# A change to a kernel

A Trainium2 kernel in raw Bass. Each change is traced through the code before it is run; then its result is given, and at the end why.

## The inputs

From the reference program:

~~~python
kernel_name = 'mk_gnn_ffn_d2_gnn_r8_1fa3ff'
~~~

The reference program's inputs, by name, type and shape:

~~~text
x: float32 [3750, 512]
src: int32 [60000]
dst: int32 [60000]
edge_type_8: int32 [60000]
edge_weight: float32 [60000]
L0_gnn_Wfc: float32 [8, 64, 512]
L0_gnn_Wa: float32 [8, 128]
L0_gnn_w1: float32 [256, 512]
L0_gnn_b1: float32 [256]
L0_gnn_w2: float32 [512, 256]
L0_gnn_b2: float32 [512]
L0_gnn_ln_g: float32 [512]
L0_gnn_ln_b: float32 [512]
L0_ffn_gate_weight: float32 [512, 16]
L0_ffn_w1: float32 [16, 512, 512]
L0_ffn_b1: float32 [16, 512]
L0_ffn_w2: float32 [16, 512, 512]
L0_ffn_b2: float32 [16, 512]
L1_gnn_W: float32 [512, 512]
L1_gnn_a_src: float32 [8, 64]
L1_gnn_a_dst: float32 [8, 64]
L1_gnn_et_emb: float32 [8, 8]
L1_gnn_ln_gamma: float32 [512]
L1_gnn_ln_beta: float32 [512]
L1_ffn_Wr: float32 [8, 512]
L1_ffn_br: float32 [8]
L1_ffn_W1: float32 [8, 512, 256]
L1_ffn_b1: float32 [8, 256]
L1_ffn_W2: float32 [8, 256, 512]
L1_ffn_b2: float32 [8, 512]
~~~

## The kernel

This version passes the check below. Parts that the changes do not touch are left out, as marked.

~~~python
from contextlib import ExitStack
import concourse.bass as bass
from concourse import mybir
F32 = mybir.dt.float32
BF16 = mybir.dt.bfloat16
I32 = mybir.dt.int32
ALU = mybir.AluOpType
ACT = mybir.ActivationFunctionType
AX = mybir.AxisListType.X
P = 128
N = 3750
D = 512
KC = D // P
NT = -(-N // P)
NPAD = NT * P
H, DH = 8, 64
E = 60000
CH = 16
GE = 256
J = GE // P
GC = 15
CL = GC * GE
EPAD = CH * CL
NG = EPAD // GE
NGR = -(-E // GE)
GS = 3
NB_PE = GC - GS
PHASES = 2
WIDE_PICK = 2 * GE
PB = NB_PE * GE // (PHASES * WIDE_PICK)
SR = PB * WIDE_PICK
PICKS = PHASES * CH * PB
SBT = 6
LEAD = 4
# ... lines 35 to 42 stand in the diff
PICKS_BEFORE = (1, 0)
STEPS_AT = (18, 21, 25, 27, 29, 33)
PEN_PARTS = 4
BOUNDS_AT = tuple(range(35, 35 + 3 * 4 * PEN_PARTS, 3))
SPREADS_AT = tuple(range(2, 18, 2))
MODS_AT = tuple(m + 2 for m in SPREADS_AT)
UNITS_TO = ((10, 33, 47, 69, 83), (9, 37, 51, 76, 90))
OH = 4
HT = NT // 2
STEPS = NGR + NT - 1
OPEN = 4
SCALE_BLOCK = 16
SCALE_RING = 64
SLOTS = 8
LOOK = NT - SLOTS
RING = LOOK + 5
WIDE = RING + 7
WIDE_FROM = 128
WIDE_GROUP = 104
HD = D // 2
GP = NG // 2
WORD = 256
PAD_DST = NPAD - 1
EPS = 1e-5
BIG = 1.0e30
TB = 3
NB = NT // TB
BT = TB * P
DFF0 = 256
E0 = 16
CAP = N // E0 * 2
Q0 = 4
PQ = CAP // Q0
E1, DFF1 = 8, 256
F1 = DFF1 // P
MT = (2 * N + E1 * (P - 1)) // P
NEVER = 9999.0
assert PB * PHASES * WIDE_PICK + GS * GE == CL and all(len(a) == GC + GS for a in TURNS_AT) and PB * PHASES <= 6 and HT * H <= P and HT * 2 == NT
assert NT % TB == 0 and MT % TB == 0 and NGR < WORD and GP <= P and J == 2 and PQ * Q0 == CAP and NG >= NGR and P * CH * GC * J == EPAD
class Chain:
    def __init__(self, eng, sem):
        self.eng, self.sem, self.base, self.k, self.i, self.per = eng, sem, 0, 0, None, 0
    def enter(self, i, per):
        self.base, self.k, self.i, self.per = self.base + self.k, 0, i, per
    def leave(self, rounds):
        assert self.k == self.per, (self.k, self.per)
        self.base, self.k, self.i = self.base + rounds * self.per, 0, None
    def __call__(self, ins):
        self.k += 1
        ins.then_inc(self.sem, 1)
        if self.i is None:
            self.eng.wait_ge(self.sem, self.base + self.k)
        else:
            self.eng.wait_ge(self.sem, self.i * self.per + (self.base + self.k))
def wait_here(eng, sem, value, passed):
    eng.wait_ge(sem, value)
    eng.sem_inc(passed, 1)
def bcast_last(ap, n):
    return ap.unsqueeze(len(ap.shape)).to_broadcast([*ap.shape, n])
class Core:
    pass
def setup(k):
    nc = k.nc
    with ExitStack() as ctx:
        sem = lambda n: nc.alloc_semaphore(name="setup_" + n)
        sb = lambda n, s, d: ctx.enter_context(nc.sbuf_tensor("setup_" + n, s, d))
        consts_ready, chain_sem, pool_chain = sem("consts_ready"), sem("chain"), sem("pool_chain")
        gate_i = sb("gate_i", [P, 1], I32)
        pmod_i = sb("pmod_i", [P, 2], I32)
        pmod = sb("pmod", [P, 2], F32)
        q7 = sb("q7", [P, P], F32)
        spread_at = sb("spread_at", [P, HT * H + P], F32)
        shifts = sb("shifts", [P, 30], I32)
        one_i = sb("one_i", [P, 30], I32)
        with nc.Block() as block:
            @block.gpsimd
            def _(pool):
                chain = Chain(pool, pool_chain)
                g = nc.gpsimd
                iota = lambda out, pattern, base=0, up=0: g.iota(out, pattern=pattern, base=base, channel_multiplier=up, allow_small_or_imprecise_dtypes=True)
                g.iota(gate_i[:, :], pattern=[[0, 1]], base=0, channel_multiplier=1)
                iota(k.steps[:, :], [[1, STEPS]])
                iota(k.node[:, :], [[P, NT]], up=1)
                iota(q7[:, :], [[0, CH], [1, H]])
                iota(spread_at[:, :], [[1, HT * H + P]], base=-HT * H)
                g.memset(one_i[:, :], 1)
                chain(g.iota(shifts[:, :], pattern=[[-1, 30]], base=29, channel_multiplier=0))
                pool.sem_inc(consts_ready, 1)
                g.memset(k.ones[:, :], 1.0)
                chain(g.memset(k.ident_wide[:, :], 0.0))
# ... lines 133 to 163 left out
def front(k, name, layer, I, w_dram, w_rows, a_heads):
    nc = k.nc
    slope = 0.01 if layer == 0 else 0.2
    with ExitStack() as ctx:
# ... lines 168 to 250 left out
        z_ready, z_copied, z_stored = sem("z_ready"), sem("z_copied"), [sem(f"z_stored{u}") for u in range(ZS)]
# ... lines 252 to 274 left out
        z_bank = lambda n: k.ps[(6, 7, 4)[n % 3] if n < Z0 else (6, 7, 4, 5)[(n - Z0) % ZS]]
        z_slot = lambda n: 2 + n % 2 if n < Z0 else (n - Z0) % ZS
# ... lines 277 to 282 left out
        def project(pe, n, c):
            if c == 0:
                pe.wait_ge(hn_t_ready, n + 1)
                if n < Z0 and n >= 3:
                    pe.wait_ge(z_copied, n - 2)
                if n >= Z0 + ZS:
                    pe.wait_ge(z_copied, n - ZS + 1)
# ... lines 290 to 292 left out
        def take_z(act, n):
# ... lines 294 to 296 left out
            nc.scalar.copy(z_slots[z_slot(n)], z_bank(n)).then_inc(z_copied, 1)
        def store_z(eng, n):
            eng.wait_ge(z_copied, n + 1)
            eng.dma_start(k.z_rows.rearrange("(t p) d -> t p d", p=P)[n], z_slots[z_slot(n)]).then_inc(z_stored[z_slot(n)], 16)
        with nc.Block() as block:
# ... lines 302 to 403 left out
            def _(dve):
# ... lines 405 to 551 left out
                for u in range(2, ZS):
                    dve.wait_ge(z_stored[u], 16 * z_times(u, Z0))
# ... lines 554 to 575 left out
            def _(pe):
# ... lines 577 to 618 left out
                for n in range(NT):
# ... lines 620 to 627 left out
                    if n in Z_AT:
                        if n == Z_AT[0]:
# ... lines 630 to 632 left out
                        for c in range(KC):
                            project(pe, Z_AT.index(n), c)
# ... lines 635 to 677 left out
                for m in range(PICKS + 1):
                    if m < PICKS:
# ... lines 680 to 682 left out
                        if m == 0:
                            pe.wait_ge(z_copied, Z0)
# ... lines 685 to 708 left out
            def _(act):
# ... lines 710 to 726 left out
                for n in range(NT):
# ... lines 728 to 737 left out
                    if n - LEAD in Z_AT:
                        i = Z_AT.index(n - LEAD)
# ... lines 740 to 772 left out
        TG = 4
        TGS = -(-TURNS // TG)
        TR = 4
        turns_of = lambda u: range(u * TG, min(TURNS, (u + 1) * TG))
        backwards_of, values_of = (False, False, True, False, True), (0, 0, 1, 2, 1)
        ag = av.rearrange("p c g j h -> p (g j) c h")
        units = [(n, c) for n in range(Z0, NT) for c in range(KC)]
        units_to = (0,) + UNITS_TO[layer] + (len(units),)
        projected = lambda n: Z0 + units_to[n + 1] // KC
# ... lines 782 to 784 left out
        class Softmax:
# ... lines 786 to 795 left out
            def sync(sp):
# ... lines 797 to 799 left out
                for b in range(Z0 // TB):
                    reload(b * TB, TB)
                for n in range(Z0, NT - 1):
# ... lines 803 to 846 left out
                    v.tensor_scalar(cc[:, 2, 0, :], k.chunk_sel[:, 1:CH + 1], out[:, CL - 1:CL], None, ALU.mult).then_inc(to_pe, 1)
                    turns[0] += 1
                    dve.wait_ge(from_pe, turns[0])
                    chain(v.tensor_copy(rows[:, :], k.ps[0][0:H, CH:2 * CH]))
                    v.tensor_tensor_scan(carry_sum[:, 1:CH + 1], rows[:, :], k.ps[0][0:H, 0:CH], 0.0, ALU.mult, ALU.add).then_inc(to_pe, 1)
                    turns[0] += 1
                    dve.wait_ge(from_pe, turns[0])
                    chain(v.tensor_tensor(back[:, :], k.ps[1][:, 0:CH], k.chunk_sel[:, 1:CH + 1], ALU.mult))
                    chain(v.tensor_reduce(init[:, :], back[:, :], AX, ALU.add))
                    chain(v.scalar_tensor_tensor(out[:, :], flags[:, 1, :], init[:, 0:1], out[:, :], ALU.mult, ALU.add))
                if layer == 0:
                    dve.wait_ge(bounds_ready, 4 * PEN_PARTS)
                else:
                    dve.wait_ge(bounds_loaded, 16)
                v.tensor_copy(pen[:, 0:1], bounds[:, TO_FIRST, CL - 1:CL])
                v.memset(carry[:, :], -BIG)
                v.memset(carry_sum[:, :], 0.0)
                chain(v.tensor_copy(pen[:, 1:2], bounds[:, TO_LAST, 0:1]))
                for n in range(2):
                    v.tensor_scalar(cc[:, n, 1, :], k.chunk_sel[:, 1:CH + 1], pen[:, n:n + 1], None, ALU.mult)
                s_dst = spread_out
                far = scan(s_dst, d, False)
                chain(v.scalar_tensor_tensor(s_dst[:, :], far, init[:, 0:1], s_dst[:, :], ALU.add, ALU.max))
                chain(v.tensor_tensor(e[:, :], e[:, :], s_dst[:, :], ALU.add))
                chain(v.scalar_tensor_tensor(e[:, :], e[:, :], slope, e[:, :], ALU.mult, ALU.max))
                if layer == 1:
                    chain(v.tensor_tensor(e[:, :], e[:, :], wide[:, 0:CL], ALU.mult))
                    dve.sem_inc(wide_read, 1)
                upto = spread_out
                far = scan(upto, e, False)
                chain(v.scalar_tensor_tensor(upto[:, :], far, init[:, 0:1], upto[:, :], ALU.add, ALU.max))
                far = scan(d, upto, True)
                chain(v.scalar_tensor_tensor(d[:, :], far, init[:, 0:1], d[:, :], ALU.add, ALU.max))
                if layer == 1:
                    chain(v.tensor_scalar(d[:, :], d[:, :], 0.0, None, ALU.max))
                for n in range(PIECES):
                    at = slice(n * PW, (n + 1) * PW)
                    v.tensor_tensor(e[:, at], e[:, at], d[:, at], ALU.subtract).then_inc(to_act, 1)
                dve.wait_ge(flags_ready, 1)
                chain(v.tensor_copy(pen[:, 2:3], flags[:, 1, CL - 1:CL]))
                v.tensor_scalar(cc[:, 2, 1, :], k.chunk_sel[:, 1:CH + 1], pen[:, 2:3], None, ALU.mult)
                dve.wait_ge(from_act, PIECES)
                scan_sum(d, spread_out)
                total = spread_out
                far = scan(total, d, True)
                for n in range(PIECES):
                    at = slice(n * PW, (n + 1) * PW)
                    v.scalar_tensor_tensor(total[:, at], far[:, at], init[:, 0:1], total[:, at], ALU.add, ALU.max).then_inc(logs_in, 1)
                for n in range(PIECES):
                    at = slice(n * PW, (n + 1) * PW)
                    dve.wait_ge(logs_out, n + 1)
                    v.tensor_tensor(e[:, at], e[:, at], total[:, at], ALU.subtract).then_inc(to_act, 1)
                dve.wait_ge(to_act, 2 * PIECES)
                for u in range(0, TGS, 2):
                    dve.wait_ge(back_pe, turns_of(u)[-1] + 1)
                    take_back(v.tensor_copy, u).then_inc(back_out, 1)
            @staticmethod
            def scalar(act):
                def take_upto(n):
                    for t in range(done[0], n):
                        take_z(act, t)
                    done[0] = n
                done = [Z0]
                if layer == 0:
                    act.wait_ge(bounds_ready, 4 * PEN_PARTS)
                else:
                    act.wait_ge(bounds_loaded, 16)
                    take_upto(projected(0))
                    act.wait_ge(wide_read, 1)
                for a, kind in enumerate((PREV, TO_FIRST)):
                    ins = nc.scalar.activation(flags[:, a, :], bounds[:, kind, :], ACT.Relu, bias=k.ones[:, 0:1])
                ins.then_inc(flags_ready, 1)
                take_upto(projected(2))
                for n in range(PIECES):
                    at = slice(n * PW, (n + 1) * PW)
                    act.wait_ge(to_act, n + 1)
                    nc.scalar.activation(spread_out[:, at], e[:, at], ACT.Exp).then_inc(from_act, 1)
                take_upto(projected(4))
                for n in range(PIECES):
                    at = slice(n * PW, (n + 1) * PW)
                    act.wait_ge(logs_in, n + 1)
                    shift = dict(bias=k.tiny[:, 0:1]) if layer == 1 else {}
                    nc.scalar.activation(spread_out[:, at], spread_out[:, at], ACT.Ln, **shift).then_inc(logs_out, 1)
                for n in range(PIECES):
                    at = slice(n * PW, (n + 1) * PW)
                    act.wait_ge(to_act, PIECES + n + 1)
                    nc.scalar.activation(e[:, at], e[:, at], ACT.Exp).then_inc(from_act, 1)
                take_upto(NT)
                for u in range(1, TGS, 2):
                    act.wait_ge(back_pe, turns_of(u)[-1] + 1)
                    take_back(nc.scalar.copy, u).then_inc(back_act, 1)
            @staticmethod
            def tensor(pe):
                for n in range(5):
                    for t, c in units[units_to[n]:units_to[n + 1]]:
                        project(pe, t, c)
                    pe.wait_ge(to_pe, 2 * n + 1)
                    nc.tensor.matmul(k.ps[0][0:H, 0:2 * CH], k.head_sel[:, :], cc[:, values_of[n], :, :].rearrange("p a c -> p (a c)"),
                                     start=True, stop=True).then_inc(from_pe, 1)
                    pe.wait_ge(to_pe, 2 * n + 2)
                    shifted = carry[:, 2:CH + 2] if backwards_of[n] else (carry_sum if values_of[n] == 2 else carry)[:, 0:CH]
                    nc.tensor.matmul(k.ps[1][:, 0:CH], k.head_sel_t[:, :], shifted, start=True, stop=True).then_inc(from_pe, 1)
                for t, c in units[units_to[5]:]:
                    project(pe, t, c)
                pe.wait_ge(z_copied, NT)
                for n in range(TURNS):
                    u = n // TG
                    if n % PT == 0:
                        pe.wait_ge(from_act, PIECES + n // PT + 1)
                    if n % TG == 0 and u >= TR:
                        pe.wait_ge((back_out, back_act)[u % 2], (u - TR) // 2 + 1)
                    nc.tensor.transpose(k.ps[2 + u % TR][:, n % TG * P:(n % TG + 1) * P], e[:, n * P:(n + 1) * P], k.ident[:, :]).then_inc(back_pe, 1)
        return Softmax
def aggregate(k, name, layer, softmax):
    nc = k.nc
    with ExitStack() as ctx:
        sem = lambda n: nc.alloc_semaphore(name=name + n)
        sb = lambda n, s, d: ctx.enter_context(nc.sbuf_tensor(name + n, s, d))
        zg = k.zg
        onehot = sb("onehot", [P, RING, J, P], F32)
        lanes_copied, scales_ready, onehot_ready, msg_ready, summed, zeroed, evicted, slot_free = (
            sem(n) for n in ("lanes_copied", "scales_ready", "onehot_ready", "msg_ready", "summed", "zeroed", "evicted", "slot_free"))
        cleared, shift_ready, act_chain, std_ready, inverse_ready = (sem(n) for n in ("cleared", "shift_ready", "act_chain", "std_ready", "inverse_ready"))
        if layer == 1:
            shift, total = (k.weights[:, :, n] for n in range(2))
            squares = k.token_slots[:, 0:NT, 1].bitcast(F32)
        gathered = [[sem(f"gathered{r}_{j}") for j in range(J)] for r in range(SLOTS)]
        lanes = k.banks[:, OPEN + 1, 0:P]
        scales = k.banks[:, 6:8, :].rearrange("p b n -> p (b n)")
        slot = lambda g: (g + 1) % SLOTS
        def onehot_slot(n):
            return n % RING if n < WIDE_FROM else RING + n - WIDE_FROM if n < WIDE_FROM + WIDE - RING else onehot_slot(n - WIDE)
        def onehot_before(n):
            return n - RING if n < WIDE_FROM else -1 if n < WIDE_FROM + WIDE - RING else n - WIDE
        def onehot_at(n):
            at = onehot_slot(n)
            return onehot[:, at, :, :] if at < RING else k.alpha[:, (at - RING) * J * P:(at - RING + 1) * J * P].rearrange("p (j n) -> p j n", j=J)
        def look(g):
            return min(LOOK + g // SCALE_BLOCK, RING - 1 if g < WIDE_GROUP else NT)
        extra_blocks = -(-(WIDE - RING) * J * P // (SCALE_BLOCK * J * H))
        assert (extra_blocks - 1) * SCALE_BLOCK <= WIDE_FROM - RING
        with nc.Block() as block:
            @block.scalar
            def _(act):
                softmax.scalar(act)
                softmax.done(act)
                softmax.reloaded(act)
                chain = Chain(act, act_chain)
                bank = lambda t: k.banks[:, (t + 1) % OPEN, :]
                def begin(t):
                    if layer == 0:
                        nc.scalar.copy(bank(t), k.zero_bf[:, 0:1].to_broadcast([P, D])).then_inc(zeroed, 1)
                    else:
                        nc.scalar.activation(bank(t), k.x[:, t, :], ACT.Identity, bias=shift[:, t:t + 1], scale=k.rstd[:, t:t + 1]).then_inc(zeroed, 1)
                def moments(t):
                    chain(nc.scalar.activation(k.res_shift[:, t:t + 1], total[:, t:t + 1], ACT.Copy, scale=-1.0 / D))
                    chain(nc.scalar.activation(bank(t), k.acc_all[:, t, :], ACT.Square, bias=k.res_shift[:, t:t + 1], accum_out=squares[:, t:t + 1]))
                if layer == 0:
                    act.sem_inc(zeroed, OPEN)
                else:
                    act.wait_ge(shift_ready, 1)
                    act.wait_ge(cleared, 1)
                    for t in range(OPEN):
                        begin(t)
                for t in range(NT):
                    if t < NT - 1:
                        act.wait_ge(summed, act.value_load(k.tile_end[0:1, t:t + 1], min_val=1, max_val=STEPS))
                    else:
                        act.wait_ge(summed, STEPS)
                    sums = dict(accum_out=total[:, t:t + 1]) if layer == 1 else {}
                    nc.scalar.activation(k.acc_all[:, t, :], bank(t), ACT.Copy, **sums).then_inc(evicted, 1)
                    act.wait_ge(evicted, t + 1)
                    if layer == 1:
                        moments(t)
                    if t + OPEN < NT:
                        begin(t + OPEN)
                if layer == 1:
                    nc.scalar.activation(squares, squares, ACT.Sqrt, bias=k.eps[:, 0:1], scale=1.0 / D).then_inc(std_ready, 1)
            @block.gpsimd
            def _(pool):
                softmax.gpsimd(pool)
                for g in range(NGR):
                    r = slot(g)
                    if g >= SLOTS:
                        pool.wait_ge(slot_free, g - SLOTS + 1)
                    for j in range(J):
                        n = g * J + j
                        pool.indirect_dma_start(zg[:, r, j, :], None, k.z_rows[:, :],
                                                bass.IndirectOffsetOnAxis(k.src_groups[:, n:n + 1], 0)).then_inc(gathered[r][j], 16)
            @block.sync
# ... lines 1037 to 2145 left out
        k.before = sb("before", [P, P], F32)
# ... lines 2147 to 2183 left out
        for layer in range(2):
# ... lines 2185 to 2241 left out
~~~

## The check

Each version is built for the chip and then run in the instruction-level simulator with its race detector on. The run must end, and the outputs must be finite and agree with the reference within bounds. A version can fail by a data race, a semaphore race, a deadlock, NaN or inf, wrong values, a read of memory that it has not written, or a refusal by the build. The simulator fills memory that was never written with NaN and refuses most reads of bytes that still belong to an earlier tile.

## Change 1, to the kernel above

~~~diff
--- before.py
+++ after.py
@@ -35,8 +35,8 @@
 HNS = 4
 DR = 5
 ZS = 4
-Z0 = 6
-Z_AT = (9, 12, 15, 18, 21, 24)
+Z0 = 9
+Z_AT = (8, 10, 12, 14, 16, 18, 20, 22, 24)
 ROW_SLOTS = 3
 TURNS_AT = ({**{50 + 3 * n: ("d", n) for n in range(GC - 3)}, 86: ("d", 12), 92: ("d", 13), 94: ("d", 14), 30: ("g", 0), 70: ("g", 1), 89: ("g", 2)},
             {**{30 + 3 * n: ("d", n) for n in range(GC - 3)}, 70: ("d", 12), 73: ("d", 13), 91: ("d", 14), 47: ("g", 0), 67: ("g", 1), 88: ("g", 2)})
~~~

### Trace

1. The diff, hunk by hunk.
- `Z0 = 6` becomes `Z0 = 9`: nine tiles are projected early instead of six. It touches `z_bank`, `z_slot`, `project`, the DVE waits on `z_stored`, the pick wait `z_copied, Z0`, the reload blocks, `units`, `projected` and `done`.
- `Z_AT` becomes nine trips, 8 to 24 in steps of 2. It touches the PE trips that project and the ScalarE trips `n - LEAD in Z_AT` that copy.

2. Do the early banks hold? The early banks are `(6, 7, 4)[n % 3]`, and `project` waits for `z_copied >= n - 2` when n >= 3. Tile 3 waits for 1 (tile 0 out of bank 6), tile 5 for 3, and tile 8 for 6 (tile 5 out of bank 4). Each wait covers the previous user of the same bank.

3. Can the denser trips lock PE against ScalarE? Tile i is projected at PE trip 8+2i. It needs the copy of tile i-3, made at ScalarE trip 8+2(i-3)+4 = 6+2i. For i=3 that is PE trip 14 against ScalarE trip 12, and for i=8 it is 24 against 22. The margin shrinks from 5 trips to 2 but stays positive. The last copy is at trip 28, inside NT = 30. What those ScalarE trips need from PE is left out, so nothing more is claimed.

4. Does the handover to the late ring hold? Late tiles 9, 10, 11, 12 use banks 6, 7, 4, 5 and have no wait in `project`. PE has passed `pe.wait_ge(z_copied, Z0)`, now 9, at m == 0, so every early copy is complete. Tile 13 waits for `z_copied >= 10`, the copy of tile 9 out of bank 6. These banks close.

5. Early slots: `2 + n % 2` gives slot 2 five tiles and slot 3 four. DVE waits for `16 * z_times(u, Z0)`. The body of `z_times` is left out; its arguments include the new Z0, so the uneven split is not shown to be a fault. Reload blocks: `Z0 // TB` = 3, covering tiles 0 to 8, then `range(Z0, NT - 1)` starts at 9. No gap.

6. Late units: `units` now has (30 - 9) * 4 = 84 entries instead of 96. `UNITS_TO` is unchanged.
- Layer 0: `units_to` = (0, 10, 33, 47, 69, 83, 84). It rises throughout.
- Layer 1: `units_to` = (0, 9, 37, 51, 76, 90, 84). The entry 90 exceeds the length, 84.
Python slicing clips on PE: `units[76:90]` yields units 76 to 83, tiles 28 and 29, and `units[90:]` is empty. PE still projects exactly tiles 9 to 29.

7. Does ScalarE clip too? `projected = lambda n: Z0 + units_to[n + 1] // KC` has no clip.
- Layer 0: `projected(2)` = 9 + 47//4 = 20 and `projected(4)` = 9 + 83//4 = 29. Tiles to 28 need 80 units, and 83 have been issued. Then `take_upto(NT)` takes tile 29. This layer closes.
- Layer 1: `projected(0)` = 9 + 2 = 11, `projected(2)` = 9 + 12 = 21, `projected(4)` = 9 + 90//4 = 9 + 22 = 31. The old value was 6 + 22 = 28. NT is 30, so `take_upto(31)` runs `take_z(act, 30)` for a tile that does not exist.

8. What does `take_z(act, 30)` meet? Its printed end copies `z_bank(30)`, bank 7, to slot 21 % 4 = 1 and increments `z_copied`. Its opening lines are left out; the copy has to be guarded by the projection, and `z_ready` is the semaphore named for it. With one completion per tile, PE supplies only 30, and a wait for a 31st cannot be met. The exact count is not printed, so this link is an inference.

9. Following the block in layer 1: ScalarE stops before the `ACT.Ln` loop, so `logs_out` never rises. DVE stays at `dve.wait_ge(logs_out, n + 1)` with n = 0. PE may pass `z_copied, NT` after tiles to 29 are copied, but its first transpose needs `from_act >= PIECES + 1`, and the second group of Exp lies behind the Ln loop. No printed line provides a further tile.

10. Could something earlier in layer 1 block? PE phase 1 ends at unit 36, tile 18, which needs `z_copied >= 15`. ScalarE first takes tiles to 10, waits for `wide_read`, which needs only scan phase 0, then takes tiles to 20. That resolves. Lines 782 to 784, next to `projected`, are left out, so a build assertion there cannot be excluded.

11. Weighing: banks, the handover and layer 0 close. The fault is the unadjusted `UNITS_TO[1]` entry 90 against 84 units, which makes ScalarE take a 31st tile on every schedule. The forecast is a hang in layer 1's softmax, with a build refusal as the lesser alternative.

Verdict before the run: it deadlocks (chance of passing: 5 in 100).

### Result

The version deadlocked.

~~~text
DeadlockException: Deadlock detected!
simulate(): machine quiescent with 45 timeline(s) still parked — deadlock:
  core 0 I-28897: parked on SemWait { wait: SyncWait { sync_type: semaphore, id: 139, ant_name: Some("front1_z_ready"), wait_mode: sem_ge_imm, wait_value: Some(31), wait_reg: None }, receive_overhead_ns: 4 }
  core 0 I-29495: parked on SemWait { wait: SyncWait { sync_type: semaphore, id: 206, ant_name: Some("aggregate1_slot_free"), wait_mode: sem_ge_imm, wait_value: Some(1), wait_reg: None }, receive_overhead_ns: 8 }
  core 0 I-31148: parked on SemWait { wait: SyncWait { sync_type: semaphore, id: 203, ant_name: Some("aggregate1_summed"), wait_mode: sem_ge_reg, wait_value: None, wait_reg: Some("SP_tmp_load_group_freed_31138") }, receive_overhead_ns: 0 }
  core 0 I-33738: parked on SemWait { wait: SyncWait { sync_type: semaphore, id: 196, ant_name: Some("front1_logs_out"), wait_mode: sem_ge_imm, wait_value: Some(1), wait_reg: None }, receive_overhead_ns: 7 }
  core 0 I-35145: parked on SemWait { wait: SyncWait { sync_type: semaphore, id: 186, ant_name: Some("front1_from_act"), wait_mode: sem_ge_imm, wait_value: Some(6), wait_reg: None }, receive_overhead_ns: 29 }
[cut]
~~~

## Trying a fix

Steps 7 to 9 found it: `front1_z_ready` waiting for 31 is `take_z(act, 30)`, `front1_logs_out` 1 is DVE, `front1_from_act` 6 is PE. The cut message names these. Entry 90 must become 78, which keeps its old boundary, the third chunk of tile 28.

~~~diff
--- before.py
+++ after.py
@@ -47,5 +47,5 @@
 SPREADS_AT = tuple(range(2, 18, 2))
 MODS_AT = tuple(m + 2 for m in SPREADS_AT)
-UNITS_TO = ((10, 33, 47, 69, 83), (9, 37, 51, 76, 90))
+UNITS_TO = ((10, 33, 47, 69, 83), (9, 37, 51, 76, 78))
 OH = 4
 HT = NT // 2
~~~

`projected(4)` becomes 9 + 78//4 = 28, so ScalarE takes tiles to 27 and goes on to `ACT.Ln`. PE projects units 76 and 77, then 78 to 83 after phase 4; tile 29 needs `z_copied` 26, already met. `take_upto(NT)` copies the last two. Layer 0 stays in range. Remaining risk: left-out store and reload lines in layer 1, or a later race that the hang hid. A pass is likely. Chance of passing: 87 in 100.

The patched version passed the check.

The run confirms the repair: the patched version, which was not run on a chip, passes with all nine early tiles. It cures the fault and gives up nothing of the change; tiles 28 and 29 are copied after the second Exp, as before. "must become 78" is too strong: 84 gives `projected(4)` = 30 = NT by the code's arithmetic. "already met" is too strong as well: PE may wait there, but ScalarE reaches 26 regardless.

## Why change 1 failed

The deciding rule comes from the code: a consumer may not wait for more tiles than its producer signals. In the passing kernel the same 90 was protected by `Z0 = 6`, which left 96 late units and gave 6 + 22 = 28 tiles. A chip would likely hang too (not run); the Trainium skill's page on debugging hangs lists unsatisfiable semaphore waits as a cause.

The trace in hindsight. The forecast was right. Step 7 decided it, after step 6 had set the unchanged limit against the smaller total. Step 8 rested on left-out lines of `take_z` and called its link an inference; the message settles it. Step 9's chain is confirmed by the parked waits. The doubts about an assertion in lines 782 to 784 (step 10) and about a lock in the early trips (step 3) are settled as well: the program was built and ran into layer 1's softmax. Step 5 left the body of `z_times` open; the patched version passed the check with the uneven split. Step 4's "have no wait in `project`" is false as worded: tiles 9 to 12 wait for `hn_t_ready` at `c == 0`. The printed lines only spare them a wait for `z_copied`, and the step's conclusion about the banks does not change.

To carry over. When a change moves work between an early and a late part, check each hand-written cumulative limit for each layer against the new total. Check the producer and the consumer apart, since a Python slice clips an excess limit while arithmetic on the same number does not.
